# A change to a kernel

A Trainium2 kernel in raw Bass. Each change is traced through the code before it is run; then its result is given, and at the end why.

## The inputs

From the reference program:

~~~python
kernel_name = 'mk_vit_tower_d1_tok_img256_r4_ca8fe8'
~~~

The reference program's inputs, by name, type and shape:

~~~text
x: float32 [16, 1, 224, 224]
L0_tok_W: float32 [64, 64]
L0_tok_b: float32 [64]
L0_attn_Wk: float32 [64, 64]
L0_attn_Wq: float32 [64, 64]
L0_attn_Wv: float32 [64, 64]
L0_attn_Wlr: float32 [64, 1]
L0_attn_blr: float32 [1]
L0_attn_Ws: float32 [2, 64, 64]
L0_attn_bs: float32 [2, 64]
L0_ffn_ln1_w: float32 [64]
L0_ffn_ln2_w: float32 [64]
L0_ffn_wq: float32 [64, 64]
L0_ffn_wk: float32 [32, 64]
L0_ffn_wv: float32 [32, 64]
L0_ffn_wo: float32 [64, 64]
L0_ffn_router_w: float32 [8, 64]
L0_ffn_w1: float32 [8, 170, 64]
L0_ffn_w2: float32 [8, 64, 170]
L0_ffn_w3: float32 [8, 170, 64]
~~~

## The kernel

This version passes the check below. Parts that the changes do not touch are left out, as marked.

~~~python
from contextlib import ExitStack
import numpy as np
import concourse.bass as bass
from concourse import mybir
F32 = mybir.dt.float32
F32R = mybir.dt.float32r
BF16 = mybir.dt.bfloat16
ALU = mybir.AluOpType
ACT = mybir.ActivationFunctionType
AX = mybir.AxisListType
IMAGES = 16
SIDE = 28
TOK = SIDE * SIDE
TP = 112
NT = TOK // TP
D = 64
PATCH = 8
NH, NKV, HD = 4, 2, 16
QK = (NH + NKV) * HD
NE, HID = 8, 170
PAIRS = NE // 2
MAIN = 128
TAIL = HID - MAIN
TAIL_W = 64 + TAIL
PAIR_W = 2 * MAIN + TAIL_W
CHUNKS = [(0, 4), (4, 7)]
BANK = 512
LR, WD, MAX_ALR, EPS_ADAM = 0.001, 0.01, 0.1, 1e-8
EPS_LN, EPS_RMS, EPS_TOP = 1e-5, 1e-6, 1e-9
NEG = -1e30
Q_ROWS = 96
C_ID = 0
C_MASK = C_ID + 128
C_SELH = C_MASK + TP
C_SELL = C_SELH + 3 * 128
C_PAIR = C_SELL + 3 * 128
C_DEN = C_PAIR + PAIRS * 128
C_FOLD = C_DEN + 128
C_LOW64 = C_FOLD + 64
C_LOW32 = C_LOW64 + 1
C_MAXROW = C_LOW32 + 1
C_RANK = C_MAXROW + NH
C_HALF = C_RANK + NT * NE
C_ALL = C_HALF + NT
def shape_constants():
# ... lines 46 to 48 left out
    for out in range(3):
        for r in range(128):
            part, d = (r % 64) // 16, r % 16
            src = (out * 2 + r // 64) * HD + d
            low = part % 2 if out < 2 else part // 2
            c[src, (C_SELL if low else C_SELH) + out * 128 + r] = 1
    for p in range(PAIRS):
        for r in range(128):
# ... lines 57 to 63 left out
    c[32:64, C_LOW32] = -1
    for h in range(NH):
        c[64 + h, C_MAXROW + h] = -1
    c[:, C_RANK:C_RANK + NT * NE] = np.tile(np.arange(NE, 0, -1), NT)
# ... lines 68 to 72 left out
    cos = np.tile(np.cos(emb).T, (NH + NKV, 1))
    sin = np.tile((np.sin(emb) * sign).T, (NH + NKV, 1))
    return c, np.stack([cos, sin], 1).astype(np.float32)
class Image:
    def __init__(self, patch, hx_row, h, x1, xt, at, a1, ke, xc, sq, sg, si, sp1, sp2, dp, dz, dz1, st, bank):
        self.patch, self.hx_row, self.h, self.x1, self.xt, self.at = patch, hx_row, h, x1, xt, at
        self.a1, self.ke, self.xc, self.sq, self.sg, self.si = a1, ke, xc, sq, sg, si
        self.sp1, self.sp2, self.dp, self.dz, self.dz1, self.st = sp1, sp2, dp, dz, dz1, st
        self.bank = bank
class Steps:
    def __init__(self, eng, sem):
        self.eng, self.sem, self.start, self.n, self.base = eng, sem, 0, 0, 0
    def round(self, i, per):
        self.n, self.base = 0, self.start + i * per
    def link(self, ins):
        self.n += 1
        ins.then_inc(self.sem, 1)
        self.eng.wait_ge(self.sem, self.base + self.n)
def vit_block(nc, A):
    ctx = ExitStack()
    with ctx:
        def sb(name, shape, dt=F32):
            return ctx.enter_context(nc.sbuf_tensor(name, shape, dt))
        def sem(name):
            return ctx.enter_context(nc.semaphore(name))
# ... lines 98 to 112 left out
        NA = 2 * QK + NKV * HD
        NB = NE
# ... lines 115 to 125 left out
        hx_store = nc.dram_tensor("hx_store", (TP, IMAGES, 2 * NT * D), F32, kind="Internal").ap()
# ... lines 127 to 148 left out
        xd2 = sb("xd2", [TP, NT, 2, D])
        xd = sb("xd", [TP, NT, 2, D])
        xh = sb("xh", [128, TOK], F32R)
        xs = sb("xs", [128, TOK], F32R)
        xm = sb("xm", [128, TOK], F32R)
        xmh = sb("xmh", [128, TOK], F32R)
        qk = sb("qk", [QK, TOK])
        qkh = sb("qkh", [QK, TOK], F32R)
        qkl = sb("qkl", [QK, TOK], F32R)
        qx = sb("qx", [Q_ROWS, NH, TOK], F32R)
        kx = sb("kx", [Q_ROWS, NKV, TOK], F32R)
        v1 = sb("v1", [TP, NT, NKV, 32])
        mx = sb("mx", [TP, NT, 32])
        pt = sb("pt", [128, 2, NH, TOK])
        mraw = pt[:].rearrange("p a h n -> p (a h n)")[:, 0:2 * PAIRS * PAIR_W]
        rden = sb("rden", [TP, NT, NH])
        ke2 = sb("ke2", [TP, NT, D + 2])
        yn = sb("yn", [128, TOK])
        qk_sin = yn[0:QK, :]
        rt = sb("rt", [TP, 8, NT, NE])
        wt = sb("wt", [TP, NT, 40])
        wth = xmh[0:40, :]
        wts = sb("wts", [40, TOK], F32R)
        bw = sb("bw", [128, 2, 448])
        su = sb("su", [128, 2, 448])
# ... lines 174 to 180 left out
        IM = []
# ... lines 182 to 192 left out
        P = ctx.enter_context(nc.psum_tensor("P", [128, 8, BANK], F32))
        flat = P[:, :, :].rearrange("p b n -> p (b n)")
        def tiles(b):
            return P[0:TP, b, 0:NT * D].rearrange("p (t f) -> p t f", f=D)
        def tok_cols(c):
            t0, t1 = CHUNKS[c]
            return slice(t0 * TP, t1 * TP)
        def width(c):
            return (CHUNKS[c][1] - CHUNKS[c][0]) * TP
        def is_image(i, which):
            return isinstance(i, int) and i == which
        def in_turn(*stages):
            order, stages = stages[0], list(stages[1:])
            for which in order:
                next(stages[which], None)
            for stage in stages:
                for _ in stage:
                    pass
        def second_pass(eng, memory, prepare, maxima, scores, after, route, experts, finish):
            none = lambda: iter(())
            in_scores = [0, 1, 0, 2, 0, 2, 0, 2, 0, 2, 2, 3, 0, 2, 3, 0, 2, 3, 0, 3, 0, 3, 0, 3, 0, 3, 0]
            in_experts = [0, 1, 0, 1, 0, 2, 0, 1, 0, 2, 0, 1, 2, 0, 1, 2, 0, 2, 0, 2, 0, 2, 0, 3, 3, 0, 3, 3, 0, 3, 0, 3, 0, 3, 0, 3, 0, 3, 0, 3, 0, 3, 0, 3, 3, 0, 3, 0, 3, 3, 0, 3, 0, 3, 3, 0, 3, 0, 3, 0, 3, 0, 3, 0, 3, 0, 3, 0, 3, 0, 3, 0, 3]
            def round_(i, first=False, second=False, last=False):
                in_turn(in_scores, scores(i), none() if first or second else finish(i - 2),
                        none() if last else memory(i + 1), none() if first else route(i - 1))
                in_turn(in_experts, none() if first else experts(i - 1), after(i),
                        none() if last else prepare(i + 1), none() if last else maxima(i + 1))
            for stage in (memory, prepare, maxima):
                in_turn([], stage(0))
            round_(0, first=True)
            round_(1, second=True)
            with eng.Fori(2, IMAGES - 1) as i:
                round_(i)
            round_(IMAGES - 1, last=True)
            in_turn([], finish(IMAGES - 2))
            for stage in (route, experts, finish):
                in_turn([], stage(IMAGES - 1))
        names = """loaded set_done weights_split wz0_ps wproj_ready dve_steps
            nws_ready wz_ps wqproj_ready hx_back hx_free pre_ps ar_ready a1_used
            xd_ready xd_ps xh_ready xs_ready qk_ps v_saved rope_done qkh_ready qkl_ready spread_ps qx_zero
            smax_ps smax_read mxt_ps mrow_act mrow_dve st_ps exp_done diag_done pv_ps pv_saved den_ps
            yn_ready rden_ready rdent_ps wo_ps logit_ps logit_read exp_r wt_ready wt_ps wth_ready wts_ready bw_ps
            bw_saved h1_ps h3_ps hh_ready y_ps z_ready z_added fold_ps out_ready out_sent
            pool_set waited tanh_z tanh_z2 rope_read rows0_ready rows1_ready held post_steps pre_steps route_steps z2_used wo_used rest_ready
            rstd_post rstd_pre silu_done var_post var_pre xd2_ps xd2_ready xm_ready xmh_ready""".split()
        S = {n: sem(n) for n in names}
        in_first = """patch_in patch_used h_ps h_saved var_ready rstd_ready x1_ready hx_stored xt_ps xt_ready proj_ps
            keys_saved alr_ready si1_ready slope1_ready a1_ready values_read z2_ps sig2 si2_ready
            dz2_ready da_ps dz1_ready grad_ps dve_steps grads_summed pool_steps""".split()
        S1 = [{n: sem(f"{n}_{s}") for n in in_first} for s in range(2)]
        def first_pass(eng, image):
            with eng.Fori(0, IMAGES // 2) as r:
                in_turn([0, 1] * 10, image(r, 0), image(r, 1))
# ... lines 246 to 270 left out
            def hx_in(i):
                sp.wait_ge(S["hx_free"], i + 1)
                sp.dma_start(hx_row,
                             hx_store[:, bass.ds(i, 1), :].rearrange("p a n -> p (a n)")).then_inc(S["hx_back"], 16)
            def result_out(i):
                sp.wait_ge(S["out_ready"], i + 2)
                sp.dma_start(A["out"][:, bass.ds(i * NT, NT), :], res[:]).then_inc(S["out_sent"], 16)
# ... lines 278 to 285 left out
        N_LOADS = 19
        @block.gpsimd
        def _(pool):
            setting = Steps(pool, S["pool_set"])
            settings = [(v1[:], 0.0), (mx[:], 0.0), (wt[:], 0.0), (gacc[:], 0.0),
                        (kx[64:96, :, :].bitcast(F32), 1.0), (wproj[:, 193:194], 0.0),
                        (v1[:, :, :, HD:HD + 1], 1.0)]
            for m in IM:
# ... lines 294 to 300 left out
            def image(r, s):
                m, S = IM[s], S1[s]
                pool.wait_ge(S["var_ready"], r + 1)
                nc.gpsimd.tensor_tensor(m.st[:, 3, :], m.st[:, 2, :], half, ALU.pow).then_inc(S["rstd_ready"], 1)
                yield
                yield
                pool.wait_ge(S["si1_ready"], r + 1)
                nc.gpsimd.tensor_tensor(m.sp1, m.si, m.sg, ALU.mult).then_inc(S["pool_steps"], 1)
                nc.gpsimd.tensor_tensor(m.sq, m.si, m.sg, ALU.add).then_inc(S["pool_steps"], 1)
                pool.wait_ge(S["pool_steps"], 2 + 2 * r)
                nc.gpsimd.tensor_tensor(m.sp1, m.sq, m.sp1, ALU.subtract).then_inc(S["slope1_ready"], 1)
                yield
            first_pass(pool, image)
            def rstd(stats, asked, given, count):
                pool.wait_ge(S[asked], count)
                nc.gpsimd.tensor_tensor(stats[:, 3, :], stats[:, 2, :], half, ALU.pow).then_inc(S[given], 1)
                pool.wait_ge(S[given], count)
            def memory(i):
                for k in range(4):
                    yield
                rstd(st, "var_pre", "rstd_pre", 2 * i + 1)
                yield
                rstd(st, "var_pre", "rstd_pre", 2 * i + 2)
                yield
            def prepare(i):
                pool.wait_ge(S["xd_ps"], 2 * i + 1)
                pool.sem_inc(S["waited"], 1)
                nc.gpsimd.memset(qx[64:96, :, :].bitcast(F32), 0.0).then_inc(S["qx_zero"], 1)
                pool.wait_ge(S["qx_zero"], i + 1)
                yield
            def maxima(i):
                yield
            def scores(i):
                for n, (kb, q0, q1) in enumerate(PIECES):
                    if q0 == kb * TP:
                        for hp in range(2):
                            pool.wait_ge(S["exp_done"], i * 22 + 2 * n + hp + 1)
                            pool.sem_inc(S["waited"], 1)
                            d = pt[0:TP, kb % 2, 2 * hp:2 * hp + 2, kb * TP:(kb + 1) * TP]
                            nc.gpsimd.affine_select(out=d, in_=d, compare_op=ALU.is_ge, fill=0.0, base=0,
                                                    pattern=[[0, 2], [1, TP]], channel_multiplier=-1
                                                    ).then_inc(S["diag_done"], 1)
                    yield
            def after(i):
                for k in range(3):
                    yield
                rstd(st2, "var_post", "rstd_post", i + 1)
                yield
            def route(i):
                yield
            def finish(i):
                yield
            def experts(j):
                for n in range(27):
                    if n % 3 == 2 and n > 2:
                        g = n // 3 - 1
                        c, p = g // PAIRS, g % PAIRS
                        w, cols = width(c), tok_cols(c)
                        if p == 0:
                            yield
                            continue
                        pool.wait_ge(S["z_ready"], 8 * j + g + 1)
                        before = zz[:, 0, 0:w] if p == 1 else zacc[:, cols]
                        ins = nc.gpsimd.tensor_tensor(zacc[:, cols], before, zz[:, g % 2, 0:w], ALU.add)
                        ins.then_inc(S["z_added"], 2 if p == 1 else 1)
                        pool.wait_ge(S["z_added"], 8 * j + g + 1)
                    yield
            second_pass(pool, memory, prepare, maxima, scores, after, route, experts, finish)
        @block.tensor
        def _(pe):
            mm = nc.tensor.matmul
            def transposes(src, rows, b, ready):
                pe.sem_inc(S["waited"], 1)
                for c, (t0, t1) in enumerate(CHUNKS):
                    for t in range(t0, t1):
                        last = nc.tensor.transpose(P[0:rows, b + c, (t - t0) * TP:(t - t0 + 1) * TP],
                                                   src(t), ident[0:TP, 0:TP])
                    last.then_inc(ready, 1)
            pe.wait_ge(S["loaded"], 16 * N_LOADS)
            pe.wait_ge(S["set_done"], 1)
            mm(P[0:D, 0, 0:D], wk_t[:], ws[0:D, 0, :], start=True, stop=True).then_inc(S["wz0_ps"], 1)
            pe.wait_ge(S["wproj_ready"], 1)
            def tiled(b, lhs, rhs, ready):
                for t in range(NT):
                    last = mm(P[0:TP, b, t * D:(t + 1) * D], lhs(t), rhs, start=True, stop=True)
                last.then_inc(ready, 1)
            def image(r, s):
# ... lines 388 to 427 left out
            pe.wait_ge(S["nws_ready"], 1)
            mm(P[0:D, 0, 0:D], wq_t[:], nws[0:D, 0, :], start=True, stop=True).then_inc(S["wz_ps"], 1)
            pe.wait_ge(S["wqproj_ready"], 1)
            pe.wait_ge(S["weights_split"], 1)
            pe.sem_inc(S["hx_free"], 1)
            def turned(src):
                return lambda t: src[:, t, :, :].rearrange("p a f -> p (a f)")
            def memory(i):
                pe.wait_ge(S["hx_back"], 16 * i + 16)
                transposes(lambda t: x1[:, t, :], D, 4, S["pre_ps"])
                yield
                pe.wait_ge(S["ar_ready"], 4 * i + 2)
                for t in range(NT):
                    last = mm(flat[0:TP, 4 * BANK + t * 128:4 * BANK + t * 128 + 128], xt[:, t * TP:(t + 1) * TP],
                              wqproj[:], start=True, stop=True)
                last.then_inc(S["pre_ps"], 1)
                yield
                pe.wait_ge(S["a1_used"], i + 1)
                transposes(lambda t: a1[:, t, 0:D], D, 4, S["pre_ps"])
                yield
                pe.wait_ge(S["ar_ready"], 4 * i + 4)
                tiled(4, lambda t: at[:, t * TP:(t + 1) * TP], nws[:, 1, :], S["pre_ps"])
                yield
                pe.wait_ge(S["z2_used"], i + 1)
                yield
            def prepare(i):
# ... lines 454 to 461 left out
                for c in range(2):
                    if c == 1:
                        pe.wait_ge(S["rope_read"], 2 * i + 1)
                    for k in range(2):
                        for w in (wah, wal):
                            last = mm(P[0:QK, k, 0:width(c)], w[:, k * QK:(k + 1) * QK],
                                      xs[:, tok_cols(c)], start=(w is wah), stop=(w is wal))
                    last.then_inc(S["qk_ps"], 1)
                    yield
                pe.wait_ge(S["rope_read"], 2 * i + 2)
                for t in range(NT):
                    for w in (wah, wal):
                        last = mm(P[0:TP, 0, t * 32:(t + 1) * 32], xs[:, t * TP:(t + 1) * TP], w[:, 2 * QK:],
                                  start=(w is wah), stop=(w is wal))
                last.then_inc(S["qk_ps"], 1)
# ... lines 477 to 479 left out
                for o in range(3):
                    for c in range(2):
                        if o:
                            pe.wait_ge(S["rows0_ready" if c == 0 else "rows1_ready"], 3 * i + o)
                        mm(P[:, c, 0:width(c)], sel[0:QK, o, :], qkh[:, tok_cols(c)], start=True, stop=False)
                        mm(P[:, c, 0:width(c)], sel[0:QK, 3 + o, :], qkl[:, tok_cols(c)], start=False,
                           stop=True).then_inc(S["spread_ps"], 1)
                    yield
            def maxima(i):
                pe.wait_ge(S["qx_zero"], i + 1)
                pe.wait_ge(S["rows0_ready"], 3 * i + 3)
                pe.wait_ge(S["rows1_ready"], 3 * i + 3)
                for qt in range(NT):
                    for h in range(NH):
                        n = qt * NH + h
                        o = (n % 2) * BANK if qt < 4 else 0
                        if n >= 2:
                            pe.wait_ge(S["smax_read"], 28 * i + n - (1 if qt < 4 else 0))
                        keys = (qt + 1) * TP
                        for k0 in range(0, keys, BANK):
                            k1 = min(keys, k0 + BANK)
                            diag = max(k0, qt * TP)
                            mm(flat[0:TP, o + k0:o + k1], qx[:, h, qt * TP:keys], kx[:, h // 2, k0:k1],
                               start=True, stop=diag >= k1)
                            if diag < k1:
                                last = mm(flat[0:TP, o + diag:o + k1], idb[:],
                                          maskb[:, diag - qt * TP:k1 - qt * TP], start=False, stop=True)
                        last.then_inc(S["smax_ps"], 1)
                        if qt >= 4 or h % 2:
                            yield
            def scores(i):
                pe.wait_ge(S["smax_read"], 28 * i + 28)
                for c, (t0, t1) in enumerate(CHUNKS):
                    for t in range(t0, t1):
                        last = mm(P[64:96, c, (t - t0) * TP:(t - t0 + 1) * TP], mx[:, t, :], ident[0:TP, 0:TP],
                                  start=True, stop=True)
                    last.then_inc(S["mxt_ps"], 1)
                pe.wait_ge(S["mrow_act"], 4 * i + 4)
                pe.wait_ge(S["mrow_dve"], 4 * i + 4)
                def weights(n):
                    kb, q0, q1 = PIECES[n]
                    for hp in range(2):
                        m = 2 * n + hp
                        if m >= 2:
                            pe.wait_ge(S["exp_done"], 22 * i + m - 1)
                        for j in range(2):
                            last = mm(P[0:TP, (m % 2) * 2 + j, 0:q1 - q0], kx[:, hp, kb * TP:(kb + 1) * TP],
                                      qx[:, 2 * hp + j, q0:q1], start=True, stop=True)
                        last.then_inc(S["st_ps"], 1)
                def values(n):
                    kb, q0, q1 = PIECES[n]
                    pe.wait_ge(S["exp_done"], 22 * i + 2 * n + 2)
                    if q0 == kb * TP:
                        pe.wait_ge(S["diag_done"], 14 * i + 2 * kb + 2)
                    c = q0 >= 448
                    for h in range(NH):
                        last = mm(P[32 * h:32 * h + 32, 6 + c, q0 - 448 * c:q1 - 448 * c], v1[:, kb, h // 2, :],
                                  pt[0:TP, kb % 2, h, q0:q1], start=(kb == 0), stop=(kb == (6 if c else 3)))
                    last.then_inc(S["pv_ps"], 1)
                weights(0)
                yield
                if not is_image(i, 0):
                    pe.wait_ge(S["out_ready"], i)
                for n in range(1, len(PIECES) + 1):
                    if n < len(PIECES):
                        weights(n)
                    values(n - 1)
                    yield
            def after(i):
                pe.wait_ge(S["pv_saved"], 2 * i + 2)
                for t in range(NT):
                    last = mm(P[0:TP, 0, t * NH:(t + 1) * NH], pv[:, t * TP:(t + 1) * TP],
                              con[:, C_DEN:C_DEN + NH], start=True, stop=True)
                last.then_inc(S["den_ps"], 1)
                yield
                pe.wait_ge(S["rden_ready"], i + 1)
# ... lines 556 to 562 left out
            def route(i):
                pe.wait_ge(S["xd2_ready"], i + 1)
                transposes(turned(xd2), 128, 4, S["xd2_ps"])
                yield
                pe.wait_ge(S["xm_ready"], 2 * i + 2)
                for t in range(NT):
                    for w in (wrh, wrl):
                        last = mm(P[0:TP, 4, t * NE:(t + 1) * NE], xm[:, t * TP:(t + 1) * TP], w[:],
                                  start=(w is wrh), stop=(w is wrl))
                last.then_inc(S["logit_ps"], 1)
                for k in range(4):
                    yield
                pe.wait_ge(S["wt_ready"], i + 1)
                transposes(lambda t: wt[:, t, :], 40, 4, S["wt_ps"])
                yield
                pe.wait_ge(S["wts_ready"], 2 * i + 2)
                yield
            def experts(j):
                def up(n):
                    c, p, k = n // 12, n // 3 % 4, n % 3
                    m = TAIL_W if k == 2 else MAIN
                    for b, ready, freed in ((2, "h1_ps", "silu_done"), (4, "h3_ps", "hh_ready")):
                        if n >= 2:
                            pe.wait_ge(S[freed], 24 * j + n - 1)
                        o = p * PAIR_W + k * MAIN + (b // 4) * PAIRS * PAIR_W
                        for w in (wmh, wml):
                            last = mm(P[0:m, b + n % 2, 0:width(c)], w[:, o:o + m], xm[:, tok_cols(c)],
                                      start=(w is wmh), stop=(w is wml))
                        last.then_inc(S[ready], 1)
                def down(g):
                    c, p = g // 4, g % 4
                    w = width(c)
                    if g >= 1:
                        pe.wait_ge(S["bw_saved"], 8 * j + g)
                    mm(P[:, 7, 0:w], selp[:, p, :], wts[:, tok_cols(c)], start=True,
                       stop=True).then_inc(S["bw_ps"], 1)
                    pe.wait_ge(S["hh_ready"], 24 * j + 3 * g + 3)
                    if g >= 1:
                        pe.wait_ge(S["z_ready"], 8 * j + g)
                    for e in range(2):
                        mm(P[64 * e:64 * e + 64, 6, 0:w], w2[:, 3 * p + e, :], hh[:, g % 2, e, 0:w], start=True,
                           stop=False)
                    for e in range(2):
                        last = mm(P[64 * e:64 * e + 64, 6, 0:w], w2[64 * e:64 * e + TAIL, 3 * p + 2, :],
                                  hh[64 * e:64 * e + TAIL, g % 2, 2, 0:w], start=False, stop=True)
                    last.then_inc(S["y_ps"], 1)
                for n in range(26):
                    if n < 24:
                        up(n)
                    if n % 3 == 1 and n > 1:
                        down(n // 3 - 1)
                    yield
            def finish(j):
                pe.wait_ge(S["z_added"], 8 * j + 8)
                for t in range(NT):
                    last = mm(P[0:TP, 6, t * D:(t + 1) * D], zacc[:, t * TP:(t + 1) * TP],
                              con[:, C_FOLD:C_FOLD + 64], start=True, stop=True)
                last.then_inc(S["fold_ps"], 1)
                yield
            second_pass(pe, memory, prepare, maxima, scores, after, route, experts, finish)
        @block.scalar
        def _(act):
            copy = lambda out, in_: nc.scalar.activation(out, in_, ACT.Copy)
            def evacuate(dst, rows, b, ps, ready, i, per, n):
                for c in range(2):
                    act.wait_ge(S[ps], i * per + n + c)
                    copy(dst[0:rows, tok_cols(c)], P[0:rows, b + c, 0:width(c)]).then_inc(S[ready], 1)
            act.wait_ge(S["set_done"], 1)
            def image(r, s):
                m, S = IM[s], S1[s]
                b = m.bank
                def evacuate(dst, n):
                    for c in range(2):
                        act.wait_ge(S["xt_ps"], 6 * r + n + c)
                        copy(dst[0:D, tok_cols(c)], P[0:D, b + c, 0:width(c)]).then_inc(S["xt_ready"], 1)
# ... lines 638 to 644 left out
                act.wait_ge(S["proj_ps"], r + 1)
                pr = flat[0:TP, b * BANK:b * BANK + NT * 256].rearrange("p (t f) -> p t f", f=256)
                nc.scalar.activation(m.sg, pr[:, :, 0:D], ACT.Sigmoid)
                copy(m.ke[:, :, 0:D], pr[:, :, D:2 * D]).then_inc(S["keys_saved"], 1)
# ... lines 649 to 659 left out
            def memory(i):
                evacuate(xt, D, 4, "pre_ps", "ar_ready", i, 6, 1)
                yield
                act.wait_ge(S["pre_ps"], 6 * i + 3)
                zq = flat[0:TP, 4 * BANK:4 * BANK + NT * 128].rearrange("p (t f) -> p t f", f=128)
                nc.scalar.activation(sg[:], zq[:, :, 0:D], ACT.Tanh, scale=0.5).then_inc(S["tanh_z"], 1)
                yield
                evacuate(at, D, 4, "pre_ps", "ar_ready", i, 6, 4)
                yield
                act.wait_ge(S["pre_ps"], 6 * i + 6)
                nc.scalar.activation(sg[:], tiles(4), ACT.Tanh, scale=0.5).then_inc(S["tanh_z2"], 1)
                yield
            def spread_rows(o, c):
                dst, first = kx if o == 2 else qx, 0 if o == 2 else 2 * o
                copy(dst[0:64, first, tok_cols(c)], P[0:64, c, 0:width(c)])
                return copy(dst[0:64, first + 1, tok_cols(c)], P[64:128, c, 0:width(c)])
# ... lines 676 to 689 left out
                    for c, taken in enumerate(("rows0_ready", "rows1_ready")):
                        act.wait_ge(S["spread_ps"], 6 * i + 2 * o + c + 1)
                        spread_rows(o, c).then_inc(S[taken], 1)
                    yield
            def maxima(i):
                yield
            def scores(i):
                act.wait_ge(S["mxt_ps"], 2 * i + 1)
                for h in range(NH):
                    nc.scalar.activation(qx[64:96, h, tok_cols(0)], P[64:96, 0, 0:width(0)], ACT.Copy,
                                         scale=con[64:96, C_MAXROW + h:C_MAXROW + h + 1]
                                         ).then_inc(S["mrow_act"], 1)
                for n, (kb, q0, q1) in enumerate(PIECES):
                    if kb >= 2:
                        act.wait_ge(S["pv_ps"], 11 * i + first_piece(kb - 1))
                    for hp in range(2):
                        m = 2 * n + hp
                        act.wait_ge(S["st_ps"], 22 * i + m + 1)
                        b = (m % 2) * 2
                        nc.scalar.activation(pt[0:TP, kb % 2, 2 * hp:2 * hp + 2, q0:q1],
                                             P[0:TP, b:b + 2, 0:q1 - q0], ACT.Exp,
                                             scale=float(HD) ** -0.5).then_inc(S["exp_done"], 1)
                    yield
                act.wait_ge(S["pv_ps"], 11 * i + 11)
                for c in range(2):
                    copy(pv[:, tok_cols(c)], P[:, 6 + c, 0:width(c)]).then_inc(S["pv_saved"], 1)
            def after(i):
                yield
            def route(i):
                evacuate(xmh, 128, 4, "xd2_ps", "xmh_ready", i, 2, 1)
                yield
                act.wait_ge(S["logit_read"], i + 1)
                nc.scalar.activation(rt[:, 1, :, :], rt[:, 0, :, :], ACT.Exp).then_inc(S["exp_r"], 1)
                for k in range(4):
                    yield
                evacuate(wth, 40, 4, "wt_ps", "wth_ready", i, 2, 1)
                yield
            def finish(i):
                yield
            def experts(j):
                for n in range(26):
                    if n < 24:
                        w = width(n // 12)
                        r = TAIL_W if n % 3 == 2 else MAIN
                        act.wait_ge(S["h1_ps"], 24 * j + n + 1)
                        if n >= 2:
                            act.wait_ge(S["hh_ready"], 24 * j + n - 1)
                        nc.scalar.activation(su[0:r, n % 2, 0:w], P[0:r, 2 + n % 2, 0:w],
                                             ACT.Silu).then_inc(S["silu_done"], 1)
                    if n % 3 == 1 and n > 1:
                        g = n // 3 - 1
                        w = width(g // 4)
                        act.wait_ge(S["bw_ps"], 8 * j + g + 1)
                        if g >= 2:
                            act.wait_ge(S["z_ready"], 8 * j + g - 1)
                        copy(bw[:, g % 2, 0:w], P[:, 7, 0:w]).then_inc(S["bw_saved"], 1)
                    yield
            second_pass(act, memory, prepare, maxima, scores, after, route, experts, finish)
        @block.vector
        def _(dve):
            V = nc.vector
            chain = Steps(dve, S["dve_steps"])
            link = chain.link
            def over_tiles(s, n=D):
                return s.unsqueeze(2).broadcast_to([TP, NT, n])
            def variance(src, centre, var, link, st, sq, xc=None):
                if centre:
                    link(V.reduce_sum(st[:, 0, :], src, axis=AX.X))
                    link(V.scalar_tensor_tensor(xc, over_tiles(st[:, 0, :]), -1.0 / D, src, ALU.mult, ALU.add))
                    src = xc
                link(V.tensor_tensor(sq, src, src, ALU.mult))
                link(V.reduce_sum(st[:, 5, :], sq, axis=AX.X))
                V.tensor_scalar(st[:, 2, :], st[:, 5, :], 1.0 / D, EPS_LN if centre else EPS_RMS, ALU.mult,
                                ALU.add).then_inc(var, 1)
# ... lines 764 to 841 left out
            def twice(dup, src, stats, ready):
                V.tensor_tensor(dup[:], src.unsqueeze(2).broadcast_to([TP, NT, 2, D]),
                                stats[:, 3, :].unsqueeze(2).unsqueeze(3).broadcast_to([TP, NT, 2, D]),
                                ALU.mult).then_inc(ready, 1)
            def low_parts(dst, high, low, b, given, ready, i):
                r = dst.shape[0]
                for c in range(2):
                    dve.wait_ge(S[given], 2 * i + c + 1)
                    V.scalar_tensor_tensor(dst[:, tok_cols(c)], high[:, tok_cols(c)].bitcast(F32),
                                           con[0:r, low:low + 1], P[0:r, b + c, 0:width(c)], ALU.mult,
                                           ALU.add).then_inc(S[ready], 1)
# ... lines 853 to 855 left out
            def memory(i):
                pre.round(i, D_MEMORY)
                yield
                zq = flat[0:TP, 4 * BANK:4 * BANK + NT * 128].rearrange("p (t f) -> p t f", f=128)
                dve.wait_ge(S["tanh_z"], i + 1)
                pre.link(V.scalar_tensor_tensor(sq[:], sg[:], 1.0, zq[:, :, 0:D], ALU.add, ALU.mult))
                V.scalar_tensor_tensor(a1[:, :, 0:D], sq[:], 0.5, zq[:, :, D:], ALU.mult,
                                       ALU.add).then_inc(S["a1_used"], 1)
                dve.wait_ge(S["a1_used"], i + 1)
                pre.link(V.tensor_tensor(h2[:], a1[:, :, 0:D], h_in, ALU.add))
                dve.sem_inc(S["hx_free"], 1)
                yield
                yield
                dve.wait_ge(S["tanh_z2"], i + 1)
                V.scalar_tensor_tensor(sq[:], sg[:], 1.0, tiles(4), ALU.add, ALU.mult).then_inc(S["z2_used"], 1)
                dve.wait_ge(S["z2_used"], i + 1)
                pre.link(V.scalar_tensor_tensor(h2[:], sq[:], 0.5, h2[:], ALU.mult, ALU.add))
                yield
                variance(h2[:], True, S["var_pre"], pre.link, st, sq[:], xc[:])
                yield
                dve.wait_ge(S["rstd_pre"], 2 * i + 1)
                pre.link(V.tensor_tensor(x2[:], xc[:], over_tiles(st[:, 3, :]), ALU.mult))
                variance(x2[:], False, S["var_pre"], pre.link, st, sq[:])
                yield
                dve.wait_ge(S["rstd_pre"], 2 * i + 2)
                twice(xd, x2[:], st, S["xd_ready"])
                assert pre.n == D_MEMORY, pre.n
                yield
# ... lines 884 to 888 left out
                    V.tensor_tensor(qk[:, tok_cols(c)], P[0:QK, 0, 0:width(c)], rope[:, 0, tok_cols(c)], ALU.mult)
                    V.tensor_tensor(qk_sin[:, tok_cols(c)], P[0:QK, 1, 0:width(c)], rope[:, 1, tok_cols(c)],
                                    ALU.mult).then_inc(S["rope_read"], 1)
                    yield
                dve.wait_ge(S["rope_read"], 2 * i + 2)
                V.tensor_tensor(qk[:], qk[:], qk_sin[:], ALU.add).then_inc(S["rope_done"], 1)
                dve.wait_ge(S["qkh_ready"], i + 1)
                V.tensor_tensor(qkl[:], qk[:], qkh[:].bitcast(F32), ALU.subtract).then_inc(S["qkl_ready"], 1)
                yield
                for o in range(3):
                    yield
            def maxima(i):
                for qt in range(NT):
                    for h in range(NH):
                        n = qt * NH + h
                        dve.wait_ge(S["smax_ps"], 28 * i + n + 1)
                        o = (n % 2) * BANK if qt < 4 else 0
                        V.reduce_max(mx[:, qt, h:h + 1], flat[0:TP, o:o + (qt + 1) * TP],
                                     axis=AX.X).then_inc(S["smax_read"], 1)
                        if qt >= 4 or h % 2:
                            yield
            def scores(i):
                dve.wait_ge(S["mxt_ps"], 2 * i + 2)
                for h in range(NH):
                    V.tensor_scalar(qx[64:96, h, tok_cols(1)], P[64:96, 1, 0:width(1)],
                                    con[64:96, C_MAXROW + h:C_MAXROW + h + 1], None,
                                    ALU.mult).then_inc(S["mrow_dve"], 1)
                yield
                if not is_image(i, 0):
                    sum_up(i - 1)
                V.tensor_copy(h2_held[:], h2[:])
                V.tensor_copy(x2_held[:], x2[:]).then_inc(S["held"], 1)
                dve.wait_ge(S["held"], i + 1)
                yield
            rank = con[0:TP, C_RANK:C_RANK + NT * NE].rearrange("p (t e) -> p t e", e=NE)
            def after(i):
                post.round(i, D_AFTER)
                link = post.link
                dve.wait_ge(S["den_ps"], i + 1)
                link(V.reciprocal(rden[:], P[0:TP, 0, 0:NT * NH].rearrange("p (t h) -> p t h", h=NH)))
                V.tensor_copy(xd2[:].rearrange("p t a (b n) -> p t (a b) n", n=32),
                              rden[:].unsqueeze(3).broadcast_to([TP, NT, NH, 32])).then_inc(S["rden_ready"], 1)
                yield
                for c in range(2):
# ... lines 933 to 946 left out
            def sum_up(i):
                V.tensor_tensor(rest[:], h2_held[:], x2_held[:], ALU.add).then_inc(S["rest_ready"], 1)
                dve.wait_ge(S["rest_ready"], i + 1)
            def route(i):
                low_parts(xm, xmh, C_LOW64, 4, "xmh_ready", "xm_ready", i)
                yield
                router.round(i, D_ROUTER)
                link = router.link
                dve.wait_ge(S["logit_ps"], i + 1)
                lg = P[0:TP, 4, 0:NT * NE].rearrange("p (t e) -> p t e", e=NE)
                link(V.reduce_max(st2[:, 0, :], lg, axis=AX.X))
                V.tensor_tensor(rs(0), lg, over_tiles(st2[:, 0, :], NE), ALU.subtract).then_inc(S["logit_read"], 1)
                yield
                dve.wait_ge(S["exp_r"], i + 1)
                link(V.reduce_sum(st2[:, 1, :], rs(1), axis=AX.X))
                link(V.reciprocal(st2[:, 1, :], st2[:, 1, :]))
                link(V.tensor_tensor(rs(1), rs(1), over_tiles(st2[:, 1, :], NE), ALU.mult))
                src = rs(1)
                for k in range(2):
                    link(V.reduce_max(st2[:, 4 + k, :], src, axis=AX.X))
                    link(V.tensor_tensor(rs(3), src, over_tiles(st2[:, 4 + k, :], NE), ALU.is_equal))
                    link(V.tensor_tensor(rs(3), rs(3), rank, ALU.mult))
                    link(V.reduce_max(st2[:, 6, :], rs(3), axis=AX.X))
                    link(V.tensor_tensor(rs(4 + k), rank, over_tiles(st2[:, 6, :], NE), ALU.is_equal))
                    if k == 0:
                        link(V.scalar_tensor_tensor(rs(2), rs(4), -2.0, rs(1), ALU.mult, ALU.add))
                        src = rs(2)
                    yield
                link(V.tensor_tensor(rs(5), rs(5), rs(4), ALU.add))
                link(V.tensor_tensor(rs(1), rs(1), rs(5), ALU.mult))
                link(V.reduce_sum(st2[:, 6, :], rs(1), axis=AX.X))
                link(V.tensor_scalar(st2[:, 6, :], st2[:, 6, :], EPS_TOP, None, ALU.add))
                link(V.reciprocal(st2[:, 6, :], st2[:, 6, :]))
                link(V.tensor_tensor(wt[:, :, 0:NE], rs(1), over_tiles(st2[:, 6, :], NE), ALU.mult))
                V.tensor_copy(wt[:, :, 32:40], wt[:, :, 0:NE]).then_inc(S["wt_ready"], 1)
                yield
                low_parts(wts, wth, C_LOW32, 4, "wth_ready", "wts_ready", i)
                assert router.n == D_ROUTER, router.n
                yield
            def experts(j):
                if is_image(j, IMAGES - 1):
                    sum_up(j)
                for n in range(27):
                    m = n - 1
                    if 0 <= m < 24:
                        w = width(m // 12)
                        r = TAIL_W if m % 3 == 2 else MAIN
                        g = m // 3
                        dve.wait_ge(S["silu_done"], 24 * j + m + 1)
                        dve.wait_ge(S["h3_ps"], 24 * j + m + 1)
                        if g >= 2:
                            dve.wait_ge(S["y_ps"], 8 * j + g - 1)
                        V.tensor_tensor(hh[0:r, g % 2, m % 3, 0:w], su[0:r, m % 2, 0:w],
                                        P[0:r, 4 + m % 2, 0:w], ALU.mult).then_inc(S["hh_ready"], 1)
                    if n % 3 == 2 and n > 2:
                        g = n // 3 - 1
                        w = width(g // 4)
                        dve.wait_ge(S["y_ps"], 8 * j + g + 1)
                        dve.wait_ge(S["bw_saved"], 8 * j + g + 1)
                        if g >= 2:
                            dve.wait_ge(S["z_added"], 8 * j + g - 1)
                        V.tensor_tensor(zz[:, g % 2, 0:w], bw[:, g % 2, 0:w], P[:, 6, 0:w],
                                        ALU.mult).then_inc(S["z_ready"], 1)
                    yield
            def finish(j):
                dve.wait_ge(S["fold_ps"], j + 1)
                dve.wait_ge(S["out_sent"], j * 16 + 16)
                V.tensor_tensor(res[:], rest[:], tiles(6), ALU.add).then_inc(S["out_ready"], 1)
                dve.wait_ge(S["out_ready"], j + 2)
                yield
            second_pass(dve, memory, prepare, maxima, scores, after, route, experts, finish)
PIECES = [(kb, q0, q1) for kb in range(NT)
          for q0, q1 in (((kb * TP, 448), (448, TOK)) if kb < 4 else ((kb * TP, TOK),))]
def first_piece(kb):
    return next(n for n, p in enumerate(PIECES) if p[0] == kb)
# ... lines 1022 to 1061 left out
def kernel(**inputs):
    import concourse.bacc as bacc
    from concourse.bass_utils import run_bass_kernel_spmd
    arrays = lay_out(**{k: np.asarray(v) for k, v in inputs.items()})
    nc = bacc.Bacc("TRN2", target_bir_lowering=False, num_devices=1)
    aps = {k: nc.dram_tensor(f"in_{k}", v.shape, F32, kind="ExternalInput").ap() for k, v in arrays.items()}
    out = nc.dram_tensor("out_tokens", (IMAGES * TOK, D), F32, kind="ExternalOutput").ap()
    aps["out"] = out.rearrange("(t p) f -> p t f", p=TP)
    vit_block(nc, aps)
    r = run_bass_kernel_spmd(nc, [{f"in_{k}": v for k, v in arrays.items()}], core_ids=[0])
    return r.results[0]["out_tokens"].reshape(IMAGES, TOK, D)
~~~

## The check

Each version is built for the chip and then run in the instruction-level simulator with its race detector on. The run must end, and the outputs must be finite and agree with the reference within bounds. A version can fail by a data race, a semaphore race, a deadlock, NaN or inf, wrong values, a read of memory that it has not written, or a refusal by the build. The simulator fills memory that was never written with NaN and refuses most reads of bytes that still belong to an earlier tile. The race detector takes semaphore waits and drains, with what follows from them, as order. Queue order serves between TensorE's matmuls and transposes, except in the row-tile case below; on another engine it does not order a compute instruction's write after an earlier compute instruction's read, whatever the distance. It also counts as data races, when nothing orders them, two engines on one PSUM bank and 32-partition quadrant, reads included; two matmuls from different row tiles of one tiling mode into one bank and quadrant; and two Pool instructions in which different Q7 cores both read or both write the same 16 partitions, the cores being counted from each operand's start partition. A wait on an engine's compute instruction covers its earlier compute instructions. Most reads of SBUF or PSUM bytes last written under another tensor's name are refused, padding included.

## Change 1, to the kernel above

~~~diff
--- before.py
+++ after.py
@@ -25,6 +25,7 @@
 PAIR_W = 2 * MAIN + TAIL_W
 CHUNKS = [(0, 4), (4, 7)]
 BANK = 512
+FILLS = sum(-(-(qt + 1) * TP // BANK) for qt in range(NT)) * NH
 LR, WD, MAX_ALR, EPS_ADAM = 0.001, 0.01, 0.1, 1e-8
 EPS_LN, EPS_RMS, EPS_TOP = 1e-5, 1e-6, 1e-9
 NEG = -1e30
@@ -158,6 +159,7 @@
         qx = sb("qx", [Q_ROWS, NH, TOK], F32R)
         kx = sb("kx", [Q_ROWS, NKV, TOK], F32R)
         v1 = sb("v1", [TP, NT, NKV, 32])
+        mx2 = sb("mx2", [TP, NT - 4, NH])
         mx = sb("mx", [TP, NT, 32])
         pt = sb("pt", [128, 2, NH, TOK])
         mraw = pt[:].rearrange("p a h n -> p (a h n)")[:, 0:2 * PAIRS * PAIR_W]
@@ -210,8 +212,8 @@
                     pass
         def second_pass(eng, memory, prepare, maxima, scores, after, route, experts, finish):
             none = lambda: iter(())
-            in_scores = [0, 1, 0, 2, 0, 2, 0, 2, 0, 2, 2, 3, 0, 2, 3, 0, 2, 3, 0, 3, 0, 3, 0, 3, 0, 3, 0]
-            in_experts = [0, 1, 0, 1, 0, 2, 0, 1, 0, 2, 0, 1, 2, 0, 1, 2, 0, 2, 0, 2, 0, 2, 0, 3, 3, 0, 3, 3, 0, 3, 0, 3, 0, 3, 0, 3, 0, 3, 0, 3, 0, 3, 0, 3, 3, 0, 3, 0, 3, 3, 0, 3, 0, 3, 3, 0, 3, 0, 3, 0, 3, 0, 3, 0, 3, 0, 3, 0, 3, 0, 3, 0, 3]
+            in_scores = [0, 1, 0, 2, 0, 2, 0, 3, 2, 0, 2, 2, 0, 2, 3, 0, 3, 2, 3, 0, 0, 3, 0, 3, 0, 3, 0, 3, 0]
+            in_experts = [0, 1, 0, 1, 0, 2, 1, 1, 0, 2, 0, 0, 2, 0, 1, 2, 0, 2, 0, 2, 0, 2, 0, 3, 3, 0, 3, 3, 0, 3, 0, 0, 3, 0, 3, 0, 3, 3, 0, 3, 0, 3, 0, 3, 3, 0, 3, 0, 3, 3, 0, 3, 0, 3, 3, 0, 3, 0, 3, 0, 3, 0, 3, 3, 0, 3, 0, 0, 3, 0, 3, 0, 3]
             def round_(i, first=False, second=False, last=False):
                 in_turn(in_scores, scores(i), none() if first or second else finish(i - 2),
                         none() if last else memory(i + 1), none() if first else route(i - 1))
@@ -230,7 +232,7 @@
         names = """loaded set_done weights_split wz0_ps wproj_ready dve_steps
             nws_ready wz_ps wqproj_ready hx_back hx_free pre_ps ar_ready a1_used
             xd_ready xd_ps xh_ready xs_ready qk_ps v_saved rope_done qkh_ready qkl_ready spread_ps qx_zero
-            smax_ps smax_read mxt_ps mrow_act mrow_dve st_ps exp_done diag_done pv_ps pv_saved den_ps
+            smax_ps smax_read max_ready mxt_ps mrow_act mrow_dve st_ps exp_done diag_done pv_ps pv_saved den_ps
             yn_ready rden_ready rdent_ps wo_ps logit_ps logit_read exp_r wt_ready wt_ps wth_ready wts_ready bw_ps
             bw_saved h1_ps h3_ps hh_ready y_ps z_ready z_added fold_ps out_ready out_sent
             pool_set waited tanh_z tanh_z2 rope_read rows0_ready rows1_ready held post_steps pre_steps route_steps z2_used wo_used rest_ready
@@ -331,6 +333,7 @@
             def maxima(i):
                 yield
             def scores(i):
+                yield
                 for n, (kb, q0, q1) in enumerate(PIECES):
                     if q0 == kb * TP:
                         for hp in range(2):
@@ -489,31 +492,33 @@
                 pe.wait_ge(S["qx_zero"], i + 1)
                 pe.wait_ge(S["rows0_ready"], 3 * i + 3)
                 pe.wait_ge(S["rows1_ready"], 3 * i + 3)
+                f = 0
                 for qt in range(NT):
                     for h in range(NH):
-                        n = qt * NH + h
-                        o = (n % 2) * BANK if qt < 4 else 0
-                        if n >= 2:
-                            pe.wait_ge(S["smax_read"], 28 * i + n - (1 if qt < 4 else 0))
                         keys = (qt + 1) * TP
                         for k0 in range(0, keys, BANK):
+                            if f >= 2:
+                                pe.wait_ge(S["smax_read"], FILLS * i + f - 1)
                             k1 = min(keys, k0 + BANK)
                             diag = max(k0, qt * TP)
-                            mm(flat[0:TP, o + k0:o + k1], qx[:, h, qt * TP:keys], kx[:, h // 2, k0:k1],
-                               start=True, stop=diag >= k1)
+                            o = (f % 2) * BANK - k0
+                            last = mm(flat[0:TP, o + k0:o + k1], qx[:, h, qt * TP:keys], kx[:, h // 2, k0:k1],
+                                      start=True, stop=diag >= k1)
                             if diag < k1:
                                 last = mm(flat[0:TP, o + diag:o + k1], idb[:],
                                           maskb[:, diag - qt * TP:k1 - qt * TP], start=False, stop=True)
-                        last.then_inc(S["smax_ps"], 1)
+                            last.then_inc(S["smax_ps"], 1)
+                            f += 1
                         if qt >= 4 or h % 2:
                             yield
             def scores(i):
-                pe.wait_ge(S["smax_read"], 28 * i + 28)
+                pe.wait_ge(S["max_ready"], i + 1)
                 for c, (t0, t1) in enumerate(CHUNKS):
                     for t in range(t0, t1):
                         last = mm(P[64:96, c, (t - t0) * TP:(t - t0 + 1) * TP], mx[:, t, :], ident[0:TP, 0:TP],
                                   start=True, stop=True)
                     last.then_inc(S["mxt_ps"], 1)
+                yield
                 pe.wait_ge(S["mrow_act"], 4 * i + 4)
                 pe.wait_ge(S["mrow_dve"], 4 * i + 4)
                 def weights(n):
@@ -575,7 +580,6 @@
                 pe.wait_ge(S["wt_ready"], i + 1)
                 transposes(lambda t: wt[:, t, :], 40, 4, S["wt_ps"])
                 yield
-                pe.wait_ge(S["wts_ready"], 2 * i + 2)
                 yield
             def experts(j):
                 def up(n):
@@ -584,6 +588,8 @@
                     for b, ready, freed in ((2, "h1_ps", "silu_done"), (4, "h3_ps", "hh_ready")):
                         if n >= 2:
                             pe.wait_ge(S[freed], 24 * j + n - 1)
+                        elif n == 0 and b == 4:
+                            pe.wait_ge(S["wts_ready"], 2 * j + 2)
                         o = p * PAIR_W + k * MAIN + (b // 4) * PAIRS * PAIR_W
                         for w in (wmh, wml):
                             last = mm(P[0:m, b + n % 2, 0:width(c)], w[:, o:o + m], xm[:, tok_cols(c)],
@@ -699,6 +705,7 @@
                     nc.scalar.activation(qx[64:96, h, tok_cols(0)], P[64:96, 0, 0:width(0)], ACT.Copy,
                                          scale=con[64:96, C_MAXROW + h:C_MAXROW + h + 1]
                                          ).then_inc(S["mrow_act"], 1)
+                yield
                 for n, (kb, q0, q1) in enumerate(PIECES):
                     if kb >= 2:
                         act.wait_ge(S["pv_ps"], 11 * i + first_piece(kb - 1))
@@ -898,15 +905,21 @@
                 for o in range(3):
                     yield
             def maxima(i):
+                f = 0
                 for qt in range(NT):
                     for h in range(NH):
-                        n = qt * NH + h
-                        dve.wait_ge(S["smax_ps"], 28 * i + n + 1)
-                        o = (n % 2) * BANK if qt < 4 else 0
-                        V.reduce_max(mx[:, qt, h:h + 1], flat[0:TP, o:o + (qt + 1) * TP],
-                                     axis=AX.X).then_inc(S["smax_read"], 1)
+                        keys = (qt + 1) * TP
+                        for k0 in range(0, keys, BANK):
+                            dve.wait_ge(S["smax_ps"], FILLS * i + f + 1)
+                            o = (f % 2) * BANK
+                            part = mx2[:, qt - 4, h:h + 1] if k0 else mx[:, qt, h:h + 1]
+                            V.reduce_max(part, flat[0:TP, o:o + min(keys - k0, BANK)],
+                                         axis=AX.X).then_inc(S["smax_read"], 1)
+                            f += 1
                         if qt >= 4 or h % 2:
                             yield
+                dve.wait_ge(S["smax_read"], FILLS * i + FILLS)
+                V.tensor_tensor(mx[:, 4:NT, 0:NH], mx[:, 4:NT, 0:NH], mx2[:], ALU.max).then_inc(S["max_ready"], 1)
             def scores(i):
                 dve.wait_ge(S["mxt_ps"], 2 * i + 2)
                 for h in range(NH):
~~~

### Trace

1. Hunks in the diff's order.
- `FILLS` is a new constant: score fills per image.
- `mx2` is a new SBUF tensor [112, 3, 4], fp32.
- `in_scores` and `in_experts` are reordered. They set the interleaving of `scores/finish/memory/route` and of `experts/after/prepare/maxima` on every engine that runs these stages.
- `max_ready` is a new semaphore.
- Pool `scores` gains a leading `yield`.
- PE `maxima` uses banks 0 and 1 alternately per fill, with new counts for `smax_ps` and `smax_read`. PE `scores` waits on `max_ready` and yields after the `mxt_ps` matmuls.
- PE `route` loses its `wts_ready` wait. PE `experts` gains it at `n == 0 and b == 4`.
- ACT `scores` gains a `yield` after the `mrow_act` copies.
- DVE `maxima` reads per fill, writes `mx` or `mx2`, then joins them with `ALU.max`.

2. `FILLS`. Keys per qt are 112, 224, 336, 448, 560, 672, 784, so the fills per head are 1, 1, 1, 1, 2, 2, 2. That is 10, times 4 heads, 40. Both engines step `f` in the same loops, so each ends at 40.

3. PE fills. `o = (f % 2) * BANK - k0`, so `o + k0` is 0 or 512, the start of bank 0 or 1.
- At qt=0, k0=0, k1=112, diag=0: the mask matmul covers columns 0..112.
- At qt=4, k0=0, k1=512, diag=448: the mask goes to columns 448..512 with mask columns 0..64. At k0=512, k1=560, diag=512: 48 columns with mask columns 64..112.
- At qt=5, k0=0, diag=560 is not below 512: `stop=True`, no mask, and the new `last =` makes the increment land on this matmul.
- At qt=6, k0=512, k1=784: 272 columns, mask at bank columns 160..272.

Each output stays in one bank. The negative `o` is harmless because every slice adds k0 or diag.

4. Is a bank refilled before it is read? Fill f waits for `FILLS * i + f - 1` reads, which is the read of fill f-2, the previous user of that bank. For f=39 that is 40i+38, covering read 37. Fills 0 and 1 follow `rows0_ready` and `rows1_ready` at 3i+3, the last evacuation by ACT of the spread rows. DVE waits for `FILLS * i + f + 1`, the fill it reads. Closed.

5. `mx2` and `max_ready`. Every cell of `mx2` is written at k0=512 for qt 4..6 and h 0..3. DVE waits for `smax_read` at 40i+40 before the join, so the join sees all partial maxima; the Trainium skill's VectorE page says a same-engine read after write needs such a wait. Both inputs are in SBUF and start at partition 0, as does the output. Can the next image's writes to `mx2` overtake the join's read? PE waits for `max_ready` i+1, then increments `mxt_ps`, and DVE waits for `mxt_ps` 2i+2 in `scores(i)` before any next `maxima`. That chain orders them, and it orders the reuse of `mx` after the PE read too.

6. New yields in `scores`. PE, ACT and Pool now use step 1 for the maxima row and start piece 0 at step 2. DVE already yielded after `mrow_dve`. Index 0 appears 13 times in the new `in_scores`, matching PE's 2 + 11 steps. PE `weights(0)` waits for `mrow_act` and `mrow_dve` from step 1 of the others, so no cycle appears here.

7. The moved `wts_ready` wait. `up(0)` first writes bank 2, whose last score was covered by the `exp_done` waits in `values`. It then waits for `wts_ready` 2j+2 before writing bank 4, and `up(1)` writes bank 5 afterwards on the same queue. `low_parts` for `wts` read banks 4 and 5, so both are freed. `down` reads `wts` later still. Closed.

8. `in_scores` order of `memory` (2) and `route` (3). The old list gives 2, 2, 2, 2, 2, 3, 2, 3, 2, 3. The new list begins `[0, 1, 0, 2, 0, 2, 0, 3, 2, 0, 2, 2, 0, 2, 3`, so route step 1 comes after only two memory steps. Both stages use bank 4 onwards on PE. Is the reuse guarded?

PE memory step 2 writes `flat[0:TP, 4 * BANK + t * 128: ...]`, 896 columns, banks 4 and 5. PE route step 1 is `pe.wait_ge(S["xd2_ready"], i + 1)` followed by `transposes(turned(xd2), 128, 4, S["xd2_ps"])`. `transposes` itself has only `pe.sem_inc(S["waited"], 1)` and no wait. It writes banks 4 and 5 over all partitions.

9. First occurrence: `round_(1, second=True)`, with `memory(2)` and `route(0)`. `xd2_ready` >= 1 belongs to `after(0)`, which drained in round 0, so it says nothing of `memory(2)`. Some of `after` is left out, but in any case that stage precedes `memory(2)` in every engine's stream.

Readers of `zq` for image 2: ACT waits `pre_ps` 15 and runs Tanh over banks 4 and 5 (`tanh_z`). DVE then waits `tanh_z` 3 and reads `zq[:, :, 0:D]` and `zq[:, :, D:]`, incrementing `a1_used`. PE learns of this only at `pe.wait_ge(S["a1_used"], i + 1)`, in memory step 3, which now sits at index 8, after the route transposes at index 7.

10. Could the score step at index 6 supply the order? It is PE scores step 4: `weights(2)` and `values(1)`, whose waits reach `exp_done` 22+4 and `diag_done`. ACT posts exponential number 4 in its scores step 3, at index 4, before the Tanh at index 5. So the PE wait covers nothing at or after the Tanh, and it covers no DVE read of `zq`. `out_ready` comes from DVE before that memory step. No path remains. The transposes are thus unordered against ACT's and DVE's reads of the same banks and quadrants. The Trainium skill's PSUM page states that such an overlap of two engines in one bank and quadrant raises a collision, and that guarding must be by bank and quadrant, not by address.

11. Reverse direction: memory step 3 at index 8 waits only for `a1_used`, then transposes `a1` into banks 4 and 5. ACT's `evacuate(xmh, ...)` and DVE's `low_parts(xm, ...)` still have to read the xd2 transposes, and PE waits for `xm_ready` only in route step 2 at index 14. This is a second unordered pair, and it also destroys data.

12. Anything earlier? Does a wait cycle stop the run first? At index 5, PE issues `zq`, ACT runs Tanh, DVE reads; at index 7, PE transposes, ACT copies, DVE forms `xm`. Every engine that runs these stages follows the same list, so each waits only on an equal or earlier step. `in_experts` also moves an `after` step ahead of a `prepare` step. The banks in the hidden part of `after` cannot be checked, so nothing is rested on it.

13. Weighing. The maxima rewrite, `mx2` and the moved wait all close. The reordered `in_scores` puts `route`'s write of banks 4 and 5 between `memory`'s product and its readers with no wait. It is missing on every schedule from round 1 on. Wrong values would follow, but the unordered access is met first. The forecast is a data race on PSUM banks 4 and 5.

Verdict before the run: it fails with a data race (chance of passing: 4 in 100).

### Result

The version failed with a data race.

~~~text
PsumBankConflict: PSUM bank conflict (core 0): Activation READ(P) and the earlier PE WRITE(P) both use PSUM bank 4, partitions 0-31, and nothing orders them: the earlier instruction is PE instruction #1453 and engine Activation is only synchronized with PE instructions through #1441.
Prior Instruction I-1383 :  PE Matmult out=[dt.float32@P_set+2384:[[4096, 128], [1, 112]]] in=[dt.float32@con_set:[[1781, 112], [1, 112]], dt.float32@xd2_set+384:[[896, 112], [1, 128]]] start_tensor_calc=True stop_tensor_calc=True is_transpose=True tile_size=(128, 128) tile_position=(0, 0)  update:S[xd2_ps]++1
Current Instruction I-3679 : ACT Activation wait:S[pre_ps]>=15 out=[dt.float32@tm2_set:[[448, 112], [1, 448]]] in=[dt.float32@P_set+2048:[[4096, 112], [128, 7], [1, 64]], 0, 0.5, 0] func=ActivationFunctionType.Tanh  update:S[tanh_z]++1
~~~

## Trying a fix

Steps 8 to 10 of the trace found this: PE #1453 is a `route` transpose posting `xd2_ps`, while the Activation is the `memory` Tanh waiting for `pre_ps` 15, synchronized only through PE #1441. Route's first turn must follow memory's fifth, whose `z2_used` wait frees banks 4 and 5.

~~~diff
--- before.py
+++ after.py
@@ -213,5 +213,5 @@
         def second_pass(eng, memory, prepare, maxima, scores, after, route, experts, finish):
             none = lambda: iter(())
-            in_scores = [0, 1, 0, 2, 0, 2, 0, 3, 2, 0, 2, 2, 0, 2, 3, 0, 3, 2, 3, 0, 0, 3, 0, 3, 0, 3, 0, 3, 0]
+            in_scores = [0, 1, 0, 2, 0, 2, 0, 2, 0, 2, 2, 3, 0, 2, 3, 0, 3, 2, 3, 0, 0, 3, 0, 3, 0, 3, 0, 3, 0]
             in_experts = [0, 1, 0, 1, 0, 2, 1, 1, 0, 2, 0, 0, 2, 0, 1, 2, 0, 2, 0, 2, 0, 2, 0, 3, 3, 0, 3, 3, 0, 3, 0, 0, 3, 0, 3, 0, 3, 3, 0, 3, 0, 3, 0, 3, 3, 0, 3, 0, 3, 3, 0, 3, 0, 3, 3, 0, 3, 0, 3, 0, 3, 0, 3, 3, 0, 3, 0, 0, 3, 0, 3, 0, 3]
             def round_(i, first=False, second=False, last=False):
~~~

All five PE memory steps now precede route's transposes, so the `z2_used` wait covers the Tanh and DVE readers, and no memory write falls between the xd2 transposes and their readers. Turn counts stay 13, 1, 7 and 8, and no tensor or semaphore changes. The remaining risk is `in_experts`, where the fourth `after` turn now precedes the second `prepare` turn; their left-out lines likely keep the order sound, but a second fault could show there. Chance of passing: 82 in 100.

The patched version passed the check.

The run confirms the order of turns for the simulator; the patched version was not run on a chip. The patch cures the fault and gives up only the early route turn. "Route's first turn must follow memory's fifth" holds for the printed waits: a wait on `a1_used` before route's transposes and one on `xm_ready` before memory's third turn could do instead, each left out where the other stage does not run. The forecast on `in_experts` rested on left-out lines.

## Why change 1 failed

The deciding rule, two engines on one PSUM bank and quadrant with nothing ordering them, is in the message. Before the change, `in_scores` let PE pass memory's `a1_used` and `z2_used` waits before route wrote there.

The Trainium skill's PSUM page says such an overlap raises `PSUM_COLLISION` and can return wrong data; transposes that ran before the readers would also overwrite `zq`. Results on a chip can therefore be wrong (not run).

The trace in hindsight. The forecast was right. Steps 8 to 10 decided it, with the same two accesses as the message.

Step 10 is wrong that the waits of `weights(2)` and `values(1)` reach "`diag_done`": piece 1 has q0 = 448 and kb * TP = 0, so `values(1)` skips that wait. Its "`out_ready` comes from DVE" rests on left-out lines: in round 1 the count needed is 1, and `finish(0)` runs in round 2.

Step 13's "from round 1 on" is too wide: the last round has no `memory`, so the fault spans rounds 1 to 14.

The second pair in step 11 is absent from the patched version, where PE memory ends before route begins. That version keeps `in_experts` and the new maxima, which settles step 12's doubt for the check only.

To carry over. When an interleaving list for stages that share PSUM banks is reordered, find for each write the wait that covers the other stage's last readers, and check that PE still issues it first.
